# A change to a kernel

A Trainium2 kernel in raw Bass. Each change is traced through the code before it is run; then its result is given, and at the end why.

## The inputs

From the reference program:

~~~python
kernel_name = 'mk_flamingo_gated_d2_seqx_r8_f5a1db'
~~~

The reference program's inputs, by name, type and shape:

~~~text
x: float32 [2, 256, 512]
ctx_4096: float32 [2, 512, 512]
mask_SxS2_bk0: bool [256, 512]
g_xattn: float32 [2]
g_ffn: float32 [2]
L0_xattn_x1_scale: float32 [1]
L0_xattn_x1_zp: float32 [1]
L0_xattn_x2_scale: float32 [1]
L0_xattn_x2_zp: float32 [1]
L0_ffn_W_base: float32 [512, 512]
L0_ffn_b_base: float32 [512]
L0_ffn_enc0: float32 [32, 512]
L0_ffn_enc1: float32 [8, 512]
L0_ffn_coefs0: float32 [3, 512, 32]
L0_ffn_coefs1: float32 [3, 512, 8]
L0_ffn_mask0: bool [3, 512, 32]
L0_ffn_mask1: bool [3, 512, 8]
L1_xattn_w_q: float32 [512, 512]
L1_xattn_w_k: float32 [128, 512]
L1_xattn_w_v: float32 [128, 512]
L1_xattn_w_out: float32 [512, 512]
L1_ffn_w_gate: float32 [1376, 512]
L1_ffn_w_up: float32 [1376, 512]
L1_ffn_w_down: float32 [512, 1376]
~~~

## The kernel

This version passes the check below. Parts that the changes do not touch are left out, as marked.

~~~python
from contextlib import ExitStack
import numpy as np
import concourse.bass as bass
from concourse import mybir
P = 128
B, SQ, SK, D = 2, 256, 512, 512
NT = B * SQ // P
KT = D // P
NH, DH, NG = 32, 16, 8
HG = NH // NG
ST = SK // P
NTERM = 6
KS = NTERM * DH
KM = KS + 3
FF = 1376
FT = -(-FF // P)
FCH = ((0, 512), (512, 512), (1024, FF - 1024))
HALF = 8 * P
NE, R0, R1 = 3, 32, 8
RR = R0 + R1
VW = 32
NCHUNK = NT * NG
NSC = NCHUNK // 4
ROUND = 12582912.0
HIDE = -(2.0 ** 127)
EPS = 1e-5
RSQRT_SEED = 519526879.0
F32, BF16, I32, U8, U32 = (mybir.dt.float32, mybir.dt.bfloat16, mybir.dt.int32, mybir.dt.uint8, mybir.dt.uint32)
ALU = mybir.AluOpType
ACT = mybir.ActivationFunctionType
AX = mybir.AxisListType
LN_PARTS = 6
LAG_T = 11
LAG_PV = 25
PRE = {
# ... lines 36 to 40 left out
POST = {
# ... lines 42 to 48 left out
BEFORE_LAST = {
# ... lines 50 to 56 left out
LAST = {
# ... lines 58 to 65 left out
TERNARY = {
# ... lines 67 to 71 left out
TERNARY_AT = (-8, 14, 36)
PREPARATION = [
    ("warm", 0, 0, 42), ("scalars",), ("warm", 0, 1, 98), ("xstats", 0), ("ln0", 0, 1), ("ln0", 0, 2), ("ln0", 0, 3),
    ("cquant", 0), ("ln0", 0, 4), ("ln0", 0, 5), ("ln0q", 0), ("q1T", 0), ("adapters",), ("csum", 0), ("r", 0),
    ("p", 0), ("vt",), ("ln1", 0, 0), ("ln1", 0, 1), ("ln1", 0, 2), ("ln1", 0, 3), ("ln1", 0, 4), ("xstats", 1),
    ("ln1", 0, 5), ("xstats", 3), ("xstats", 2), ("we",), ("hT", 0, 1), ("k", 0, 0), ("y0", 0, 0), ("bias", 0),
    ("y0", 0, 1), ("ln0", 1, 1), ("ln0", 1, 2), ("y0", 0, 2), ("y0", 0, 3), ("y0up", 0), ("ln2", 0, 0), ("ln2", 0, 1),
    ("k", 0, 1), ("k", 0, 2), ("ln2", 0, 2), ("k", 0, 3), ("ln2", 0, 3), ("v", 0, 0), ("ln0", 1, 3), ("ln2", 0, 4),
    ("ln2", 0, 5), ("ln0", 1, 4), ("hT", 0, 2), ("k", 1, 0), ("ln0", 1, 5), ("ln0q", 1), ("ln0r", 1), ("q", 0, 0),
    ("ln0", 2, 5), ("ksplit", 0), ("q", 0, 1), ("ln0q", 2), ("q", 0, 2), ("q1T", 1), ("q", 0, 3), ("ln0r", 2),
    ("k", 1, 1), ("ln0", 3, 5), ("v", 1, 0), ("v", 0, 1), ("cquant", 1), ("r", 1), ("qsplit", 0), ("v", 0, 2),
    ("ln0q", 3), ("p", 1), ("q1T", 2), ("ln0r", 3), ("mask",), ("v", 0, 3), ("csum", 1), ("k", 1, 2), ("r", 2),
    ("vcopy", 0), ("k", 1, 3), ("v", 1, 1), ("ksplit", 1), ("v", 1, 2), ("p", 2), ("v", 1, 3),
]
EARLY = {
    0: [("q1T", 3), ("vcopy", 1)], 2: [("r", 3)], 7: [("p", 3)],
}
CLAMPED = (2,)
OT_LAG = 5
S_BANKS, T_BANKS = 3, 2
def of_tile(stage, t):
    return (stage[0], t) + stage[1:]
def placed(table):
    return [(at, stage) for at, stages in table.items() for stage in stages]
def fillers():
    f = {}
    def put(at, stage):
        f.setdefault(at, []).append(stage)
    for sc in range(NSC):
        put(16 * sc + LAG_PV + OT_LAG, ("oT", sc))
    for at, stage in placed(EARLY):
        put(at, stage)
    for n in range(1, NT):
        for at, stage in placed(PRE):
            put(32 * (n - 1) + at, of_tile(stage, n))
    for t in range(NT):
        for at, stage in placed((POST, POST, BEFORE_LAST, LAST)[t]):
            put(32 * (t + 1) + at, of_tile(stage, t))
    for w, o in enumerate(TERNARY_AT):
        for at, stage in placed(TERNARY):
            if w or stage[0] != "fload":
                put(o + at, of_tile(stage, w))
    return f
def schedule():
    s = list(PREPARATION)
    f = fillers()
    steps = 4 * NCHUNK
    for j in range(min(f), max(max(f) + 1, steps)):
        if 0 <= j < steps:
            s.append(("s", j))
        if 4 <= j < steps + 4:
            s.append(("negmax", j // 4 - 1, j % 4))
        if (j - LAG_T + 1) % 4 == 0 and 0 <= (j - LAG_T + 1) // 4 < NCHUNK:
            s.append(("m", (j - LAG_T + 1) // 4))
        if 0 <= j - LAG_T < steps:
            s.append(("t", (j - LAG_T) // 4, (j - LAG_T) % 4))
        i = j - LAG_PV
        if i >= 0 and i % 16 < 4 and i // 16 < NSC:
            s.append(("pv", i // 16, i % 16))
        if i >= 4 and i % 16 == 4 and i // 16 < NSC:
            s.append(("oev", i // 16))
        if j == steps + LAG_T:
            s.append(("tail",))
        s += f.get(j, [])
    return s
def drain_stage(use):
    kind = use[0]
    other = {"k": "ksplit", "q": "qsplit", "v": "vcopy", "y0": "y0up", "y1": "y1up", "y2": "y2up", "o": "oev"}
    if kind in other:
        return (other[kind],) + use[1:]
    return {"we": ("we",), "g": ("gu",) + use[1:] + (0,), "u": ("hidden",) + use[1:]}.get(kind, use)
def psum_uses(stages):
    at = {stage: n for n, stage in enumerate(stages)}
    where, count, busy_until = {}, [0] * 8, [-1] * 8
    pool = list(range(8))
    def take(use, now, banks):
        i = min(banks, key=lambda b: busy_until[b])
        assert busy_until[i] < now or use[0] == "we", f"no bank is free for {use}"
        where[use] = (i, count[i])
        count[i] += 1
        busy_until[i] = at[drain_stage(use)]
    for now, stage in enumerate(stages):
        kind = stage[0]
        if kind == "s":
            if stage[1] == 0:
                pool = list(range(S_BANKS + T_BANKS, 8))
            take(stage, now, [stage[1] % S_BANKS])
        elif kind == "t":
            take(stage, now, [S_BANKS + (ST * stage[1] + stage[2]) % T_BANKS])
        elif kind == "m":
            take(stage, now, pool)
        elif kind == "pv" and stage[2] == 0:
            take(("o", stage[1]), now, pool)
        elif kind == "tail":
            pool = list(range(S_BANKS)) + list(range(S_BANKS + T_BANKS, 8))
        elif kind == "we":
            for k in range(KT):
                take(("we", k), now, pool)
        elif kind == "gu":
            take(("g", "u")[stage[3]:][:1] + stage[1:3], now, pool)
        elif kind in ("k", "v", "q", "y0", "y1", "y2"):
            if stage[2] == 0:
                take(stage[:2], now, pool)
        elif kind in ("warm", "vt", "csum", "q1T", "r", "p", "hT", "oT", "aT", "f1T", "f2T", "fscale"):
            take(stage, now, pool)
    return where
def gated_blocks_kernel(nc, x_in, ctx_in, ctxT_in, mask_in, scalars_in, wT_in, bias_in, enc_in, coef_in,
                        cmask_in, dft_in, wqT_in, wkvT_in, woT_in, wg_in, wu_in, wd_in, out):
    SCHEDULE = schedule()
    USE = psum_uses(SCHEDULE)
    ctx = ExitStack()
    with ctx:
        def sb(name, shape, dt):
            return ctx.enter_context(nc.sbuf_tensor(name, shape, dt))
        def sem(name):
            return ctx.enter_context(nc.semaphore(name))
        bank = [ctx.enter_context(nc.psum_tensor(f"bank{i}", [P, 512], F32)) for i in range(8)]
# ... lines 189 to 194 left out
        woT = sb("woT", [P, KT, D], F32)
        vp = sb("vp", [P, B * ST, NG, VW], F32)
        kst = sb("kst", [P, B, NG, SK], BF16)
        qst = sb("qst", [P, 2, NH, P], BF16)
        maskb = sb("maskb", [P, SQ // P, SK], BF16)
        ident_f = sb("ident_f", [P, P], F32)
        ident_b = sb("ident_b", [P, HG, P], BF16)
        ones_f = sb("ones_f", [P, P], F32)
        ones_b = sb("ones_b", [P, P], BF16)
# ... lines 204 to 244 left out
        unround = sb("unround", [P, 2], F32)
        mx = sb("mx", [P, 2, HG], F32)
        mr = sb("mr", [P, HG], F32)
        m3 = sb("m3", [P, 2, HG, 3], BF16)
        rec = sb("rec", [P, HG, 4], F32)
        fs = sb("fs", [P, 2, 12], F32)
        wsum = sb("wsum", [P, 3, 4], F32)
# ... lines 252 to 254 left out
        q_dram = [nc.dram_tensor(f"q_parts{t}", (3, DH, NH * P), BF16, kind="Internal").ap() for t in range(NT)]
        k_dram = [nc.dram_tensor(f"k_parts{b}", (3, DH, NG * SK), BF16, kind="Internal").ap() for b in range(B)]
# ... lines 257 to 260 left out
        ld_ctx0 = [sem(f"ctx0_loaded{k}") for k in range(KT)]
        ld_ctx1 = sem("ctx1_loaded")
        ld_ctxT = [sem(f"ctxT_loaded{b}") for b in range(B)]
        ld_ffn = [sem(f"ffn_loaded{w}") for w in range(3)]
        parts_stored = [sem(f"parts_stored{i}") for i in range(3)]
        k_stacked = [sem(f"k_stacked{b}") for b in range(B)]
        q_stacked = [sem(f"q_stacked{t}") for t in range(NT)]
        out_stored = sem("out_stored")
        consts_ready = sem("consts_ready")
        ones_ready = sem("ones_ready")
        kones_ready = sem("kones_ready")
        tanh_ready = sem("tanh_ready")
        scalars_ready = sem("scalars_ready")
        ctx_scaled = sem("ctx_scaled")
        ctx_rounded = sem("ctx_rounded")
        ctx_quantised = sem("ctx_quantised")
        unround_ready = sem("unround_ready")
        h0_ready = sem("h0_ready")
        h0_scaled = sem("h0_scaled")
        h0_rounded = sem("h0_rounded")
        first_added = sem("first_added")
        q1_ready = sem("q1_ready")
        h_ready = sem("h_ready")
        bias_added = sem("bias_added")
        bias_scaled = sem("bias_scaled")
        adapters_ready = sem("adapters_ready")
        mask_ready = sem("mask_ready")
        float_copied = sem("float_copied")
        remainder_ready = sem("remainder_ready")
        part2_ready = sem("part2_ready")
        part3_ready = sem("part3_ready")
        negmax_step = sem("negmax_step")
        negmax_ready = sem("negmax_ready")
        pv_done = sem("pv_done")
        hq_ready = sem("hq_ready")
        gate_squared = sem("gate_squared")
        hid_q_ready = sem("hid_q_ready")
        abs_done = sem("abs_done")
        dve_wsum = sem("wsum_ready")
        wscale_ready = sem("wscale_ready")
        w_scaled = sem("w_scaled")
        w_clamped = sem("w_clamped")
        ternary_ready = sem("ternary_ready")
        dve_step = sem("dve_step")
        pool_step = sem("pool_step")
        def free_bank(pe, use):
            i, before = USE[use]
            if before:
                pe.wait_ge(drained[i], before)
            return bank[i]
        def bank_at(pe, use, k):
            return free_bank(pe, use) if k == 0 else bank[USE[use][0]]
        def fill(use):
            return filled[USE[use][0]]
        def drain(use):
            return drained[USE[use][0]]
        def wait_filled(eng, use):
            i, before = USE[use]
            eng.wait_ge(filled[i], before + 1)
            return bank[i]
        def wait_drained(eng, use):
            i, before = USE[use]
            eng.wait_ge(drained[i], before + 1)
        def tb(t):
            return t // (SQ // P), t % (SQ // P)
        WFF = ((wg_in, KT * FF), (wu_in, KT * FF), (wd_in, FT * D))
        def piece(w, i):
            n = WFF[w][1] // 4
            return slice(i * n, (i + 1) * n)
        HT_ORDER = [s for s in SCHEDULE if s[0] == "hT"]
        HT_READER = {s: (("y0", s[1]) if s[2] == 1 else ("q", s[1])) for s in HT_ORDER}
        LN_H = [s for s in SCHEDULE if s[0] in ("ln1", "ln2") and s[2] == LN_PARTS - 1]
        SPLITS = [s for s in SCHEDULE if s[0] in ("ksplit", "qsplit")]
        block = ctx.enter_context(nc.Block())
        @block.sync
        def _(sp):
            sp.dma_start(x[:, 0, :], x_in[:, 0, :]).then_inc(ld_x[0], 16)
            for k in range(KT):
                sp.dma_start(ctx_n[:, 0, k], ctx_in[0, :, k]).then_inc(ld_ctx0[k], 16)
            sp.dma_start(coef, coef_in).then_inc(ld_coef, 16)
            sp.dma_start(cmask, cmask_in).then_inc(ld_coef, 16)
            sp.dma_start(dft, dft_in).then_inc(ld_dft, 16)
            sp.dma_start(enc, enc_in).then_inc(ld_enc, 16)
            sp.dma_start(wT[:, :, :], wT_in).then_inc(ld_wT, 16)
            sp.dma_start(bias[:, :], bias_in.partition_broadcast(P)).then_inc(ld_bias, 16)
            sp.dma_start(ctx_T[:, 0], ctxT_in[0]).then_inc(ld_ctxT[0], 16)
            sp.dma_start(wkvT, wkvT_in).then_inc(ld_wkv, 16)
            for t in range(1, NT):
                sp.dma_start(x[:, t, :], x_in[:, t, :]).then_inc(ld_x[t], 16)
            sp.dma_start(wqT[:, :, :], wqT_in).then_inc(ld_wq, 16)
            sp.dma_start(mask_u8, mask_in).then_inc(ld_mask, 16)
            sp.dma_start(ctx_T[:, 1], ctxT_in[1]).then_inc(ld_ctxT[1], 16)
            sp.dma_start(ctx_n[:, 1], ctx_in[1]).then_inc(ld_ctx1, 16)
            sp.dma_start(stage_w[:, 0:WFF[0][1]], WFF[0][0]).then_inc(ld_ffn[0], 16)
            sp.dma_start(woT[:, :, :], woT_in).then_inc(ld_wo, 16)
            for stage in SCHEDULE:
                kind = stage[0]
                if kind in ("ksplit", "qsplit"):
                    n, i = SPLITS.index(stage), stage[1]
                    dram, done = (k_dram[i], k_stacked[i]) if kind == "ksplit" else (q_dram[i], q_stacked[i])
                    for part in range(3):
                        if part == 0:
                            wait_drained(sp, (kind[0], i))
                        else:
                            sp.wait_ge((part2_ready, part3_ready)[part - 1], n + 1)
                        sp.dma_start(dram[part].rearrange("d (g n) -> g d n", g=NG),
                                     parts[:, part, :]).then_inc(parts_stored[part], 16)
                    if kind == "qsplit" and i >= 2:
                        wait_filled(sp, ("t", NG * (i - 2) + NG - 1, ST - 1))
                    if kind == "qsplit" and i == 1:
                        wait_filled(sp, ("we", KT - 1))
                        sp.wait_ge(mask_ready, SQ // P)
                    if kind == "ksplit":
                        for part in range(3):
                            sp.wait_ge(parts_stored[part], 16 * (n + 1))
                        for term, count in ((0, 3), (3, 2), (5, 1)):
                            sp.dma_start(kst[term * DH:(term + count) * DH, i, :, :],
                                         dram[0:count].rearrange("a d n -> (a d) n")).then_inc(done, 16)
                    else:
                        for part, (term, count) in enumerate(((0, 3), (3, 2), (5, 1))):
                            sp.wait_ge(parts_stored[part], 16 * (n + 1))
                            rows = dram[part]
                            src = bass.AP(tensor=rows.tensor, offset=rows.offset, ap=[[0, count]] + [list(a) for a in rows.ap])
                            sp.dma_start(qst[term * DH:(term + count) * DH, i % 2, :, :], src).then_inc(done, 16)
                elif kind == "y2up":
# ... lines 386 to 390 left out
        def _(pool):
# ... lines 392 to 396 left out
            pool.wait_ge(pool_step, 1)
            nc.gpsimd.affine_select(out=ident_f[:, :], in_=ident_f[:, :], compare_op=ALU.not_equal, fill=1.0, base=0,
                                    pattern=[[-1, P]], channel_multiplier=1).then_inc(pool_step, 1)
            pool.wait_ge(pool_step, 2)
            nc.gpsimd.tensor_copy(ident_b[:, 0, :], ident_f[:, :]).then_inc(consts_ready, 1)
            nc.gpsimd.tensor_copy(ident_b[:, 1, :], ident_f[:, :]).then_inc(consts_ready, 1)
            pool.wait_ge(consts_ready, 2)
            nc.gpsimd.tensor_copy(ident_b[:, 2:4, :].rearrange("p a b -> p (a b)").bitcast(U32),
                                  ident_b[:, 0:2, :].rearrange("p a b -> p (a b)").bitcast(U32)).then_inc(pool_step, 1)
            pool.wait_ge(pool_step, 3)
            for stage in SCHEDULE:
                kind = stage[0]
                if kind == "scalars":
# ... lines 410 to 414 left out
                    pool.wait_ge(kones_ready, 2)
                elif kind == "r" and stage[1]:
                    n = stage[1]
                    wait_drained(pool, ("csum", n // (SQ // P)))
                    pool.wait_ge(h0_ready, n)
                    nc.gpsimd.tensor_tensor(x[:, n, :], x[:, n, :], h2[:, :], ALU.add).then_inc(first_added, 1)
                elif kind == "p" and stage[1]:
                    n = stage[1]
                    wait_drained(pool, stage)
                    pool.wait_ge(first_added, 2 * n - 1)
                    nc.gpsimd.tensor_tensor(x[:, n, :], x[:, n, :], product[:, :], ALU.add).then_inc(first_added, 1)
                elif kind == "bias":
                    n = stage[1]
                    pool.wait_ge(h_ready, LN_H.index(("ln1", n, LN_PARTS - 1)) + 1)
                    pool.wait_ge(bias_scaled, 1)
                    if n:
                        pool.wait_ge(first_added, 2 * n)
                    else:
                        wait_drained(pool, ("p", 0))
                    nc.gpsimd.tensor_tensor(x[:, n, :], x[:, n, :], bias[:, :], ALU.add).then_inc(bias_added, 1)
# ... lines 435 to 438 left out
                elif kind == "fround":
# ... lines 440 to 443 left out
                    nc.gpsimd.tensor_scalar(stage_w[:, piece(w, i)], stage_w[:, piece(w, i)], wscale[:, w:w + 1], ROUND,
                                            ALU.mult, ALU.add).then_inc(w_scaled, 1)
                elif kind == "fternary" and stage[2] in CLAMPED:
                    w, i = stage[1:]
                    pool.wait_ge(w_clamped, len(CLAMPED) * w + CLAMPED.index(i) + 1)
                    nc.gpsimd.tensor_scalar(tern[w][:, piece(w, i)], stage_w[:, piece(w, i)], -ROUND, 1.0,
                                            ALU.add, ALU.mult).then_inc(ternary_ready, 1)
        @block.tensor
        def _(pe):
            mm, tr = nc.tensor.matmul, nc.tensor.transpose
            for stage in SCHEDULE:
                kind, t = stage[0], (stage[1] if len(stage) > 1 else 0)
                b, nt = tb(t)
                if kind == "warm":
                    pe.wait_ge(ones_ready, 2)
                    o = free_bank(pe, stage)
                    for n in range(stage[3]):
                        i = mm(o[:, 0:P], ones_b[:, :], ones_b[:, :], start=True, stop=True)
                        if n >= stage[3] - 2:
                            i.then_inc((fill(stage), drain(stage))[n - stage[3] + 2], 1)
                elif kind == "vt":
                    pe.wait_ge(adapters_ready, 1)
                    pe.wait_ge(ld_dft, 16)
                    o = free_bank(pe, stage)
                    for k in range(KT):
                        i = mm(o[0:RR, :], coef[:, k, 0, :], dft[:, k, :], start=(k == 0), stop=(k == KT - 1))
                    i.then_inc(fill(stage), 1)
                elif kind == "we":
                    pe.wait_ge(ld_enc, 16)
                    wait_drained(pe, ("vt",))
                    for k in range(KT):
                        o = free_bank(pe, ("we", k))
                        mm(o[:, :], enc[:, k * P:(k + 1) * P], vt_sb[:, :], start=True,
                           stop=True).then_inc(fill(("we", k)), 1)
                elif kind == "csum":
                    pe.wait_ge(ctx_quantised, KT * (t + 1))
                    o = free_bank(pe, stage)
                    for k in range(KT):
                        i = mm(o[:, :], ones_b[:, :], q2[:, t, k, :], start=(k == 0), stop=(k == KT - 1))
                    i.then_inc(fill(stage), 1)
                elif kind == "q1T":
                    pe.wait_ge(consts_ready, 1)
                    pe.wait_ge(q1_ready, t + 1)
                    o = free_bank(pe, stage)[:, 0:256].bitcast(BF16)
                    for k in range(KT):
                        i = tr(o[:, k * P:(k + 1) * P], q1[:, k * P:(k + 1) * P], ident_b[:, 0, :])
                    i.then_inc(fill(stage), 1)
                elif kind == "r":
                    wait_drained(pe, ("q1T", t))
                    o = free_bank(pe, stage)
                    for k in range(KT):
                        i = mm(o[:, 0:1], q1T[:, k, :], ones_b[:, 0:1], start=(k == 0), stop=(k == KT - 1))
                    i.then_inc(fill(stage), 1)
                elif kind == "p":
                    wait_drained(pe, ("q1T", t))
                    pe.wait_ge(ctx_quantised, KT * (b + 1))
                    o = free_bank(pe, stage)
                    for k in range(KT):
                        i = mm(o[:, :], q1T[:, k, :], q2[:, b, k, :], start=(k == 0), stop=(k == KT - 1))
                    i.then_inc(fill(stage), 1)
                elif kind == "hT":
                    pe.wait_ge(h_ready, HT_ORDER.index(stage) + 1)
                    o = free_bank(pe, stage)
                    for k in range(KT):
                        i = tr(o[:, k * P:(k + 1) * P], h[:, k * P:(k + 1) * P], ident_f[:, :])
                    i.then_inc(fill(stage), 1)
                elif kind == "y0":
                    k = stage[2]
# ... lines 512 to 514 left out
                    if t == 0:
                        wait_drained(pe, ("we", k))
                    i = mm(o[:, :], hT[:, k, :], wT[:, k, :], start=(k == 0), stop=(k == KT - 1))
                    if k == KT - 1:
                        i.then_inc(fill(("y0", t)), 1)
                elif kind == "q":
                    c = stage[2]
# ... lines 522 to 525 left out
                    for k in range(KT):
                        i = mm(o[:, c * P:(c + 1) * P], wqT[:, k, c * P:(c + 1) * P], hT[:, k, :],
                               start=(k == 0), stop=(k == KT - 1))
                    if c == KT - 1:
                        i.then_inc(fill(("q", t)), 1)
                elif kind == "k":
                    k = stage[2]
                    o = bank_at(pe, ("k", t), k)
                    if k == 0:
                        pe.wait_ge(ld_wkv, 16)
                        pe.wait_ge(ld_ctxT[t], 16)
                    i = mm(o[:, :], wkvT[:, 0, k, :], ctx_T[:, t, k, :], start=(k == 0), stop=(k == KT - 1))
                    if k == KT - 1:
                        i.then_inc(fill(("k", t)), 1)
                elif kind == "v":
                    c = stage[2]
                    o = bank_at(pe, ("v", t), c)
                    for k in range(KT):
                        i = mm(o[:, c * P:(c + 1) * P], ctx_T[:, t, k, c * P:(c + 1) * P], wkvT[:, 1, k, :],
                               start=(k == 0), stop=(k == KT - 1))
                    if c == ST - 1:
                        i.then_inc(fill(("v", t)), 1)
                elif kind == "fscale":
                    pe.wait_ge(dve_wsum, t + 1)
                    o = free_bank(pe, stage)
                    mm(o[:, 0:1], ones_f[:, :], wtot[:, t:t + 1], start=True, stop=True).then_inc(fill(stage), 1)
                elif kind == "s":
                    j = stage[1]
                    tile, g, hh = j // 32, j // 4 % NG, j % 4
                    if j % 32 == 0:
                        pe.wait_ge(q_stacked[tile], 16 * 3)
                        pe.wait_ge(k_stacked[tb(tile)[0]], 16 * 3)
                    o = free_bank(pe, stage)
                    mm(o[:, :], qst[0:KS, tile % 2, g * HG + hh, :], kst[0:KS, tb(tile)[0], g, :], start=True,
                       stop=True).then_inc(fill(stage), 1)
                elif kind == "m":
                    c = stage[1]
                    pe.wait_ge(negmax_ready, c + 1)
                    o = free_bank(pe, stage)
                    for hh in range(HG):
                        i = mm(o[KS:KM, hh * P:(hh + 1) * P], m3[:, c % 2, hh, :], ident_b[:, 0, :], start=True, stop=True)
                    i.then_inc(fill(stage), 1)
                elif kind == "t":
                    c, s = stage[1:]
                    tile, g = c // NG, c % NG
                    b, nt = tb(tile)
                    if s == 0:
                        wait_drained(pe, ("m", c))
                        if c == 0:
                            pe.wait_ge(kones_ready, 2)
                            pe.wait_ge(pool_step, 3)
                            pe.wait_ge(mask_ready, SQ // P)
                    o = free_bank(pe, stage)
                    mm(o[:, :], kst[0:KM, b, g, s * P:(s + 1) * P],
                       qst[0:KM, tile % 2, g * HG:(g + 1) * HG, :], start=True, stop=False)
                    mm(o[:, :], maskb[:, nt, s * P:(s + 1) * P], ident_b[:, :, :], start=False,
                       stop=True).then_inc(fill(stage), 1)
                elif kind == "pv":
                    sc, s = stage[1:]
                    b = tb(sc // 2)[0]
                    if s == 0:
                        wait_drained(pe, ("v", b))
                        o = free_bank(pe, ("o", sc))
                    o = bank[USE[("o", sc)][0]]
                    wait_drained(pe, ("t", 4 * sc + 3, s))
                    for gi in range(4):
                        i = mm(o[gi * VW:(gi + 1) * VW, :], vp[:, b * ST + s, (sc % 2) * 4 + gi, :], pt[:, gi, s, :],
                               start=(s == 0), stop=(s == ST - 1))
                    i.then_inc(pv_done if s < ST - 1 else fill(("o", sc)), 1)
                elif kind == "oT":
                    sc = stage[1]
                    wait_drained(pe, ("o", sc))
                    o = free_bank(pe, stage)
                    for hh in range(HG):
                        i = tr(o[:, hh * P:(hh + 1) * P], o_sb[:, hh * P:(hh + 1) * P], ident_f[:, :])
                    i.then_inc(fill(stage), 1)
                elif kind == "aT":
                    half = stage[2]
                    wait_drained(pe, ("oT", 2 * t + half))
                    o = free_bank(pe, stage)
                    for k in range(2 * half, 2 * half + 2):
                        i = tr(o[:, k * P:(k + 1) * P], attn[:, k * P:(k + 1) * P], ident_f[:, :])
                    i.then_inc(fill(stage), 1)
                elif kind == "y1":
                    k = stage[2]
                    o = bank_at(pe, ("y1", t), k)
                    if k % 2 == 0:
                        wait_drained(pe, ("aT", t, k // 2))
                        pe.wait_ge(ld_wo, 16)
                    i = mm(o[:, :], aT[:, k, :], woT[:, k, :], start=(k == 0), stop=(k == KT - 1))
                    if k == KT - 1:
                        i.then_inc(fill(("y1", t)), 1)
                elif kind == "f1T":
                    pe.wait_ge(hq_ready, t + 1)
                    o = free_bank(pe, stage)[:, 0:256].bitcast(BF16)
                    for k in range(KT):
                        i = tr(o[:, k * P:(k + 1) * P], hq[:, k * P:(k + 1) * P], ident_b[:, 0, :])
                    i.then_inc(fill(stage), 1)
                elif kind == "gu":
                    c0, n = FCH[stage[2]]
                    w = stage[3]
                    use = ("gu"[w],) + stage[1:3]
# ... lines 628 to 630 left out
                    for k in range(KT):
                        i = mm(o[:, 0:n], hqT[:, k, :], tern[w][:, k * FF + c0:k * FF + c0 + n], start=(k == 0),
                               stop=(k == KT - 1))
                    i.then_inc(fill(use), 1)
                elif kind == "f2T":
                    k0, k1 = ((0, HALF // P), (HALF // P, FT))[stage[2]]
                    pe.wait_ge(hid_q_ready, 2 * t + stage[2] + 1)
                    o = free_bank(pe, stage)[:, :].bitcast(BF16)
                    for k in range(k0, k1):
                        i = tr(o[:, (k - k0) * P:(k - k0 + 1) * P], hid_q[:, k * P:(k + 1) * P], ident_b[:, 0, :])
                    i.then_inc(fill(stage), 1)
                elif kind == "y2":
                    o = bank_at(pe, ("y2", t), stage[2])
# ... lines 644 to 647 left out
                    for k in range(*((0, 4), (4, 8), (8, FT))[stage[2]]):
                        i = mm(o[:, :], hid_qT[:, k, :], tern[2][:, k * D:(k + 1) * D], start=(k == 0), stop=(k == FT - 1))
                    if stage[2] == 2:
                        i.then_inc(fill(("y2", t)), 1)
        @block.scalar
        def _(act):
# ... lines 654 to 656 left out
            fn(th[:, :], scr[:, 0:4], ACT.Tanh).then_inc(tanh_ready, 1)
            for stage in SCHEDULE:
                kind, t = stage[0], (stage[1] if len(stage) > 1 else 0)
                if kind == "cquant":
                    act.wait_ge(scalars_ready, 1)
                    for k in range(KT):
                        act.wait_ge(ld_ctx1 if t else ld_ctx0[k], 16)
                        fn(ctx_n[:, t, k, :], ctx_n[:, t, k, :], ACT.Relu, scale=cst[:, RS2:RS2 + 1],
                           bias=scr[:, 7:8]).then_inc(ctx_scaled, 1)
                elif kind == "ln0q" and t:
                    act.wait_ge(h0_ready, t)
                    fn(h0, h0, ACT.Relu, scale=cst[:, RS1:RS1 + 1], bias=scr[:, 6:7]).then_inc(h0_scaled, 1)
                elif kind == "ln0r":
# ... lines 670 to 672 left out
                    fn(q1[:, :], h0, ACT.Identity, bias=unround[:, 1:2]).then_inc(q1_ready, 1)
                elif kind == "r" and t:
                    o = wait_filled(act, stage)
                    if t > 1:
                        wait_drained(act, ("p", t - 1))
                    else:
                        wait_drained(act, ("p", 0))
                    fn(rowt[:, :], o[:, 0:1], ACT.Identity, scale=cst[:, NAZ2:NAZ2 + 1],
                       bias=cst[:, KZZ:KZZ + 1]).then_inc(drain(stage), 1)
                elif kind == "p" and t:
                    o = wait_filled(act, stage)
                    wait_drained(act, ("r", t))
# ... lines 685 to 696 left out
                elif kind == "hT":
                    n = HT_ORDER.index(stage)
                    o = wait_filled(act, stage)
                    if n:
                        wait_filled(act, HT_READER[HT_ORDER[n - 1]])
                    fn(hT[:, :, :], o[:, :].rearrange("p (k n) -> p k n", k=KT), ACT.Copy).then_inc(drain(stage), 1)
                elif kind in ("ksplit", "qsplit"):
                    n = SPLITS.index(stage)
                    use = ("k" if kind == "ksplit" else "q", t)
                    scale = 1.0 if kind == "ksplit" else DH ** -0.5
                    o = wait_filled(act, use)
                    if n:
# ... lines 709 to 715 left out
                elif kind == "vcopy":
                    o = wait_filled(act, ("v", t))
                    act.wait_ge(kones_ready, 2)
                    ov = o[:, :].rearrange("p (s g d) -> p s g d", s=ST, g=NG)
                    fn(vp[:, t * ST:(t + 1) * ST, :, 0:DH], ov, ACT.Copy).then_inc(drain(("v", t)), 1)
                elif kind == "fabs":
                    w, i = stage[1:]
                    act.wait_ge(ld_ffn[w], 16)
                    fn(tern[w][:, piece(w, i)], stage_w[:, piece(w, i)], ACT.Abs,
                       accum_out=wsum[:, w, i:i + 1]).then_inc(abs_done, 1)
                elif kind == "fternary" and stage[2] not in CLAMPED:
                    w, i = stage[1:]
                    act.wait_ge(w_scaled, 4 * w + i + 1)
# ... lines 729 to 732 left out
                elif kind == "m":
                    c = stage[1]
                    o = wait_filled(act, stage)
                    fn(qst[KS:KM, c // NG % 2, c % NG * HG:(c % NG + 1) * HG, :],
                       o[KS:KM, :].rearrange("p (h n) -> p h n", h=HG), ACT.Copy).then_inc(drain(stage), 1)
                elif kind == "t":
                    c, s = stage[1:]
                    o = wait_filled(act, stage)
                    sc = c // 4
                    if sc and c % 4 == 0:
                        if s < ST - 1:
                            act.wait_ge(pv_done, 3 * (sc - 1) + s + 1)
                        else:
                            wait_filled(act, ("o", sc - 1))
                    if c == 0 and s == 0:
                        act.wait_ge(ctx_quantised, B * KT)
                        wait_filled(act, ("k", 1))
# ... lines 750 to 757 left out
                elif kind == "aT":
                    k = slice(2 * stage[2], 2 * stage[2] + 2)
                    o = wait_filled(act, stage)
                    if t:
# ... lines 762 to 764 left out
                elif kind == "f1T":
                    o = wait_filled(act, stage)[:, 0:256].bitcast(BF16)
                    wait_filled(act, ("u", t - 1, 2) if t else ("p", NT - 1))
                    fn(hqT[:, :, :], o.rearrange("p (k n) -> p k n", k=KT), ACT.Copy).then_inc(drain(stage), 1)
                elif kind == "gu" and stage[3] == 0:
                    c0, n = FCH[stage[2]]
                    o = wait_filled(act, ("g",) + stage[1:3])
                    if t and stage[2] == 0:
                        act.wait_ge(hid_q_ready, 2 * t)
                    if t == 0 and stage[2] == 0:
                        wait_filled(act, ("vt",))
                    fn(gate[:, c0:c0 + n], o[:, 0:n], ACT.Relu).then_inc(drain(("g",) + stage[1:3]), 1)
# ... lines 777 to 785 left out
        def _(dve):
            v = nc.vector
            steps, last = [0], {}
            def link(chain, i):
                steps[0] += 1
                last[chain] = steps[0]
                i.then_inc(dve_step, 1)
            def after(chain):
                dve.wait_ge(dve_step, last[chain])
            def norm_part(which, src, dst, k, cols=slice(0, 1), done=None):
                stats, moments, newton = norm[which]
                half, y, u = newton[:, 0, cols], newton[:, 1, cols], newton[:, 2, cols]
# ... lines 798 to 806 left out
                elif k < LN_PARTS - 1:
                    after(which)
                    if cols.stop - cols.start == 1:
                        link(which, v.tensor_scalar(u, y, y, half, ALU.mult, ALU.mult))
                    else:
                        link(which, v.tensor_tensor(u, y, y, ALU.mult))
                        after(which)
                        link(which, v.tensor_tensor(u, u, half, ALU.mult))
                    after(which)
                    link(which, v.scalar_tensor_tensor(out=y, in0=u, scalar=1.5, in1=y, op0=ALU.add, op1=ALU.mult))
                else:
                    after(which)
                    i = v.tensor_scalar(dst, src, moments[:, cols.start, 0:1], newton[:, 1, cols], ALU.subtract, ALU.mult)
                    if done is None:
                        link(which, i)
                    else:
                        i.then_inc(done, 1)
            def before(stage, kind):
                s = [a for a in SCHEDULE[:SCHEDULE.index(stage)] if a[0] == kind]
                return s[-1] if s else None
            link("hidden", v.memset(hid_q[:, FF:FT * P], 0.0))
            after("hidden")
            for stage in SCHEDULE:
                kind, t = stage[0], (stage[1] if len(stage) > 1 else 0)
                b, nt = tb(t)
                if kind == "scalars":
                    dve.wait_ge(ld_scal, 16)
# ... lines 834 to 854 left out
                elif kind == "xstats":
                    dve.wait_ge(ld_x[t], 16)
                    norm_part("ln0", x[:, t, :], None, 0, slice(t, t + 1))
                elif kind == "ln0":
                    k = stage[2]
                    cols = slice(t, t + 1) if t == 0 or k == LN_PARTS - 1 else slice(1, NT)
                    if t and k == LN_PARTS - 1:
                        dve.wait_ge(q1_ready, t)
                    norm_part("ln0", x[:, t, :], h0, k, cols, done=h0_ready if t and k == LN_PARTS - 1 else None)
                elif kind == "ln0r":
                    dve.wait_ge(h0_scaled, t)
                    v.tensor_scalar(h0, h0, 255.0, ROUND, ALU.min, ALU.add).then_inc(h0_rounded, 1)
                elif kind == "ln0q" and t == 0:
                    after("ln0")
                    link("ln0", v.tensor_scalar(h0, h0, cst[:, RS1:RS1 + 1], scr[:, 6:7], ALU.mult, ALU.add))
# ... lines 870 to 887 left out
                elif kind == "csum":
# ... lines 889 to 892 left out
                    wait_drained(dve, stage)
                elif kind == "r" and t == 0:
                    o = wait_filled(dve, stage)
                    v.tensor_scalar(rowt[:, :], o[:, 0:1], cst[:, NAZ2:NAZ2 + 1], cst[:, KZZ:KZZ + 1], ALU.mult,
                                    ALU.add).then_inc(drain(stage), 1)
                    wait_drained(dve, stage)
                    link("x", v.scalar_tensor_tensor(out=x[:, t, :], in0=x[:, t, :], scalar=rowt[:, 0:1], in1=h2[:, :],
                                                op0=ALU.add, op1=ALU.add))
                elif kind == "p" and t == 0:
                    o = wait_filled(dve, stage)
                    after("x")
# ... lines 904 to 906 left out
                elif kind in ("ln1", "ln2"):
                    k = stage[2]
                    if k == LN_PARTS - 1 and before(stage, "hT"):
                        wait_filled(dve, before(stage, "hT"))
                    if t and stage[0] == "ln1" and k == 0:
                        dve.wait_ge(first_added, 2 * t)
                    norm_part("pre", x[:, t, :], h[:, :], k, done=h_ready)
                elif kind == "bias" and t == 0:
                    dve.wait_ge(ld_bias, 16)
                    v.tensor_scalar(bias[:, :], bias[:, :], th[:, 2:3], None, ALU.mult).then_inc(bias_scaled, 1)
# ... lines 917 to 922 left out
                elif kind in ("ksplit", "qsplit"):
                    n = SPLITS.index(stage)
                    dve.wait_ge(float_copied, n + 1)
                    wait_drained(dve, (kind[0], t))
# ... lines 927 to 929 left out
                elif kind == "mask":
                    dve.wait_ge(ld_mask, 16)
                    for i in range(SQ // P):
                        v.tensor_scalar(maskb[:, i, :], mask_u8[:, i, :], -1.0, -HIDE, ALU.add, ALU.mult).then_inc(mask_ready, 1)
                    dve.wait_ge(mask_ready, SQ // P)
                elif kind == "s":
# ... lines 936 to 942 left out
                elif kind == "negmax":
# ... lines 944 to 958 left out
                    if k == 3:
                        i = v.tensor_tensor(m3[:, c % 2, :, 2], mr[:, :], m3[:, c % 2, :, 1], ALU.subtract)
                    i.then_inc(negmax_step if k < 3 else negmax_ready, 1)
                elif kind == "oT":
                    sc = stage[1]
                    ov = wait_filled(dve, stage)[:, :].rearrange("p (h g s) -> p h g s", h=HG, g=4)
                    if sc >= 2:
                        wait_filled(dve, ("aT", sc // 2 - 1, sc % 2))
# ... lines 967 to 976 left out
                elif kind == "ln3":
# ... lines 978 to 997 left out
                    else:
                        after("post")
                        link("post", v.tensor_scalar(h2[:, :], h2[:, :], f[:, 2:3], ROUND, ALU.mult, ALU.add))
                        wait_filled(dve, ("f1T", t - 1) if t else ("q1T", NT - 1))
                        after("post")
                        v.tensor_scalar(hq[:, :], h2[:, :], ROUND + 127, ROUND, ALU.min, ALU.subtract).then_inc(hq_ready, 1)
# ... lines 1004 to 1074 left out
def inverse_transform():
    j = np.arange(D)
    m = np.empty((D, D))
    m[0] = 1 / np.sqrt(D)
    for k in range(1, (D - 1) // 2 + 1):
        m[2 * k - 1] = np.sqrt(2 / D) * np.cos(2 * np.pi * k * j / D)
        m[2 * k] = np.sqrt(2 / D) * np.sin(2 * np.pi * k * j / D)
    m[D - 1] = (-1.0) ** j / np.sqrt(D)
    return (0.5 * m).astype(np.float32)
def rows_on_partitions(a):
    return a.reshape(-1, P, a.shape[-1]).transpose(1, 0, 2)
def kernel(**inputs):
# ... lines 1087 to 1116 left out
    t = {k: nc.dram_tensor(f"in_{k}", v.shape, mybir.dt.from_np(v.dtype), kind="ExternalInput").ap()
         for k, v in arrays.items()}
    out = nc.dram_tensor("out", (B * SQ, D), F32, kind="ExternalOutput").ap()
# ... lines 1120 to 1125 left out
~~~

## The check

Each version is built for the chip and then run in the instruction-level simulator with its race detector on. The run must end, and the outputs must be finite and agree with the reference within bounds. A version can fail by a data race, a semaphore race, a deadlock, NaN or inf, wrong values, a read of memory that it has not written, or a refusal by the build. The simulator fills memory that was never written with NaN and refuses most reads of bytes that still belong to an earlier tile.

## Change 1, to the kernel above

~~~diff
--- before.py
+++ after.py
@@ -117,14 +117,21 @@
     f = fillers()
     steps = 4 * NCHUNK
     for j in range(min(f), max(max(f) + 1, steps)):
+        i = j - LAG_T
+        pair = 0 <= i < steps and i % 2 == 1
+        halved = pair and j < steps
+        if pair:
+            s += [("t", i // 4, i % 4 - 1), ("t", i // 4, i % 4)]
+        if halved:
+            s.append(("hide", i // 4, i % 4 // 2, 0))
         if 0 <= j < steps:
             s.append(("s", j))
+        if halved:
+            s.append(("hide", i // 4, i % 4 // 2, 1))
         if 4 <= j < steps + 4:
             s.append(("negmax", j // 4 - 1, j % 4))
         if (j - LAG_T + 1) % 4 == 0 and 0 <= (j - LAG_T + 1) // 4 < NCHUNK:
             s.append(("m", (j - LAG_T + 1) // 4))
-        if 0 <= j - LAG_T < steps:
-            s.append(("t", (j - LAG_T) // 4, (j - LAG_T) % 4))
         i = j - LAG_PV
         if i >= 0 and i % 16 < 4 and i // 16 < NSC:
             s.append(("pv", i // 16, i % 16))
@@ -327,6 +334,7 @@
         def piece(w, i):
             n = WFF[w][1] // 4
             return slice(i * n, (i + 1) * n)
+        HALVED = {("t", s[1], 2 * s[2] + i) for s in SCHEDULE if s[0] == "hide" for i in range(2)}
         HT_ORDER = [s for s in SCHEDULE if s[0] == "hT"]
         HT_READER = {s: (("y0", s[1]) if s[2] == 1 else ("q", s[1])) for s in HT_ORDER}
         LN_H = [s for s in SCHEDULE if s[0] in ("ln1", "ln2") and s[2] == LN_PARTS - 1]
@@ -578,8 +586,19 @@
                     o = free_bank(pe, stage)
                     mm(o[:, :], kst[0:KM, b, g, s * P:(s + 1) * P],
                        qst[0:KM, tile % 2, g * HG:(g + 1) * HG, :], start=True, stop=False)
-                    mm(o[:, :], maskb[:, nt, s * P:(s + 1) * P], ident_b[:, :, :], start=False,
-                       stop=True).then_inc(fill(stage), 1)
+                    if stage not in HALVED:
+                        mm(o[:, :], maskb[:, nt, s * P:(s + 1) * P], ident_b[:, :, :], start=False,
+                           stop=True).then_inc(fill(stage), 1)
+                elif kind == "hide":
+                    c, pair, turn = stage[1:]
+                    nt = tb(c // NG)[1]
+                    for rows in range(2):
+                        s = 2 * pair + (rows + turn) % 2
+                        n = slice(rows * P // 2, (rows + 1) * P // 2)
+                        o = bank[USE[("t", c, s)][0]][:, :].rearrange("p (h n) -> p h n", h=HG)
+                        i = mm(o[:, :, n], maskb[n, nt, s * P:(s + 1) * P], ident_b[n, :, n], start=False, stop=(turn == 1))
+                        if turn:
+                            i.then_inc(fill(("t", c, s)), 1)
                 elif kind == "pv":
                     sc, s = stage[1:]
                     b = tb(sc // 2)[0]
~~~

### Trace

1. The hunks, in order.
 - `schedule()`: `t` stages are emitted two at a time, when `i = j - LAG_T` is odd, before `("s", j)`. Where `j < steps`, `("hide", c, pair, 0)` and `("hide", c, pair, 1)` stand on either side of `("s", j)`. The old single `t` after `m` is gone.
 - `HALVED`: the set of `t` stages whose mask product is split.
 - PE branches: `t` omits its mask matmul and its fill increment for `HALVED` stages. A new `hide` branch touches banks 3 and 4, `maskb`, `ident_b` and `fill(("t", c, s))`.

2. Coverage of `t` stages. The first pair is i=1 at j=12: `t(0,0)`, `t(0,1)`. i=3 at j=14 gives `t(0,2)`, `t(0,3)`. A middle pair, i=21 at j=32, gives `t(5,0)`, `t(5,1)`. The last is i=127 at j=138. Is every index 0..127 emitted? The pairs cover (0,1), ..., (126,127), each once. `BEFORE_LAST` and `LAST` put stages at 32*(t+1)+at, but those tables are left out. `("tail",)` at j=139 was already needed after `t` 127 in the old order, where `t` 127 stood at j=138, so the loop reaches j=138.

3. Bounds of the halving. j is even for odd i, so the last halved pair is j=126, i=115, `t(28,2)`, `t(28,3)`. From j=128 (i=117, `t(29,0)`, `t(29,1)`) no `s` exists, `halved` is false, and the `stage not in HALVED` branch keeps the full mask matmul. `i % 4 // 2` is 0 for 1 and 1 for 3, and `2 * s[2] + i` gives slots {0,1} or {2,3}. Names agree.

4. Does the bank allocator still accept the schedule? `t` takes `S_BANKS + (4c+s) % 2`: slot 0 in bank 3, slot 1 in bank 4. `busy_until` is the stage's own index, because `drain_stage` returns `use` for `t`, so two successive uses of a bank have strictly increasing indices. Pool users keep their relative order; `hide` takes nothing and only shifts indices. `min` over `busy_until` therefore chooses as before. At `tail`, all `t` and `s` stages lie behind.

5. Fill counts. For c=0, pair=0, turn 0: rows=0 gives s=0 with partitions 0:64 into bank 3; rows=1 gives s=1 with 64:128 into bank 4. Turn 1: rows=0 gives s=(0+1)%2=1, partitions 0:64, bank 4, increment; rows=1 gives s=0, partitions 64:128, bank 3, increment. Each bank gets both halves and exactly one increment. `wait_filled` expects `before + 1`, which holds with one increment per use.

6. Operands. `maskb[n, nt, s*P:(s+1)*P]` is [64,128] bf16 and `ident_b[n, :, n]` is [64,4,64] with the same start partition, 0 or 64, a legal row position. The output `[128,4,64]` has 256 fp32 columns, steps of 128, inside one bank. Values: for query q in `n`, only partition q of the identity is nonzero, and it lies in the same half; the other half would contribute zero. Every (key, head, query) receives its mask term once, and `HIDE` is unchanged. `nt = tb(c // NG)[1]` equals the old `tb(tile)[1]`.

7. Written bits. `mm(... start=True, stop=False)` of `t` writes all 512 columns on 128 partitions of bank 3; the next `t` does so in bank 4. The Trainium skill's PSUM page says a start clears only its own bank, so the second start does not harm the first sum. All four `hide` matmuls add where the bit is set.

8. `stop`. In bank 3, columns 0:64 of each head last saw `stop=False`; only columns 64:128 saw `stop=True`. Could the read be wrong? The PSUM page says the last-matmul flag has no observable effect and that a synchronised read inside a group is allowed. This closes for the chip's rules; whether a builder check watches it is not shown.

9. Row tiles. Partitions 0:64 and 64:128 are different row tiles and may run together, which is an error when they write one bank. PE order is `t` (99 rows, bank 3), `t` (bank 4), hide (low, 3), hide (high, 4), `s(j)` (96 rows, banks 0..2), hide (low, 4), hide (high, 3). Neighbours low/high always name different banks. Is high/4 followed by low/4 a clash? `s(j)` stands between them. `qst[0:KS]`, rows 0..95, overlaps both halves, so it cannot share the array with either. low/3 and high/3 are further apart. `t` with 99 rows likewise overlaps both halves before turn 0. After turn 1 come full-row matmuls such as `m` or `pv`, or fillers in other banks.

10. Does the increment on high/3 cover low/3? The tensor-engine page states that matmuls start and complete in program order, and that one increment on the last tile is sound. ACT thus reads bank 3 after all three writes. While high/3 may still run, ACT could only touch bank 4, and its stage order makes it wait for bank 3 first.

11. Waits before the hides. The `t` with s=0, c=0 waits `kones_ready`, `pool_step` 3 and `mask_ready`; it precedes every `hide` on PE. `maskb` is written once by `mask` and `ident_b` is complete at `pool_step` 3. `free_bank` for 3 and 4 is called in `t`, ahead of the hides, so a drained bank is guaranteed.

12. Deadlock: ACT at `t(c,s)` now waits for a `hide` behind `s(j)`. `s(j)` needs the drain of `s(j-3)`, done by DVE at that earlier stage (its lines are left out, but `drain_stage` names `s` itself). DVE up to `s(j-3)` depends on stages before it; the nearest earlier pair is at j-4, needing `s(j-4)` and so `s(j-7)`. The chain goes strictly backwards.
 At j=32, `s(32)` also waits `q_stacked[1]`, fed by `qsplit` 1. ACT reaches `t(5,0)` in stage order after the fillers of j≤31. `of_tile` places `PRE` for tile 1 at `at`, whose table is left out; the old order also had ACT's j=32 `t` stage ahead of j=32 fillers with its PE matmul behind `s(32)`, so `qsplit` 1 had to be earlier already. For `qsplit` 2, SP waits `t(7,3)`, filled at j=42, well before `s(64)`.

13. `m` and `pv`. `m(c)` is at j=4c+10, before `t(c,0)` at 4c+12. `m(c+1)` at 4c+14 follows both the pair and its hides on PE, so ACT can finish `t(c,2)`, `t(c,3)` before it needs `m(c+1)`. `pv(sc,0)` at 16sc+25 needs `t(4sc+3,0)`, issued at 16sc+24; slots 2 and 3, at 16sc+26, precede `pv(sc,2)` at 16sc+27.
 ACT's reuse of `pt` for s=0,1 at 16sc+12 needs `pv` of sc-1 at 16sc+9 and 16sc+10; s=3 at 16sc+14 needs 16sc+12. All lie earlier on PE.

14. Buffer reuse of `qst`: SP's wait on the filled count of `t(8(i-2)+7, 3)` now meets a later matmul than the one reading `qst`, and in-order completion covers the read. ACT's `m` copy writes the other group's columns, rows 96:99, ordered as before through `negmax_ready` and the fill.

15. Weighing. No fault was found in indices, counts, order or values. The riskiest new access is the pair of row halves adding into one bank, closed by the alternating `(rows + turn) % 2` and by `s(j)` lying between the turns. The remaining doubts are how a detector models row tiles and the half-covered `stop`. The forecast is a pass.

Verdict before the run: it passes the check (chance of passing: 77 in 100).

### Result

The version failed with a data race.

~~~text
PsumBankConflict: PSUM bank conflict (core 0): PE WRITE(bank4) and the earlier PE WRITE(bank4) both use PSUM bank 4, partitions 0-31, and nothing orders them: the earlier instruction is PE instruction #301 and engine PE is only synchronized with PE instructions through #296. PSUM collision: two Tensor Engine matmuls from different row tiles (stationary operands at SBUF partitions 64 and 0, tiling mode 64x128) write the same PSUM bank quadrant (partitions 0-127 and 0-127) without ordering. The PE array runs different row tiles of one tiling mode concurrently; on trn2 this is NRT error 1004 (PSUM_COLLISION) at 4 or more fp32 columns per matmul and silently wrong sums at 1-2 columns.
Prior Instruction I-636 :  PE Matmult out=[dt.float32@bank4_set+64:[[512, 128], [128, 4], [1, 64]]] in=[dt.bfloat16@ident_b_set+32832:[[512, 64], [128, 4], [1, 64]], dt.bfloat16@maskb_set+65664:[[1024, 64], [1, 128]]] start_tensor_calc=False stop_tensor_calc=False tile_size=(64, 128) tile_position=(64, 0) 
Current Instruction I-639 :  PE Matmult out=[dt.float32@bank4_set:[[512, 128], [128, 4], [1, 64]]] in=[dt.bfloat16@ident_b_set:[[512, 64], [128, 4], [1, 64]], dt.bfloat16@maskb_set+128:[[1024, 64], [1, 128]]] start_tensor_calc=False stop_tensor_calc=True tile_size=(64, 128) tile_position=(0, 0)  update:S[psum_filled4]++1
~~~

## Trying a fix

The message sets PE write I-636 (#301, position (64, 0)) against PE write I-639 (position (0, 0)), both in mode 64x128 on bank 4. They are the `hide` matmuls on `maskb[n, ...]`: turn 0 with rows=1 gives s=1, partitions 64:128; turn 1 with rows=0 gives s=1, partitions 0:64. Only `("s", j)` stands between them, and step 9 took its 96 rows for an order. It supplies none: PE is synchronised only through #296. Bank 3 has the same slip, low half in turn 0 and high half in turn 1. A repair that keeps both row halves adding into one bank must supply completion of both turn 0 writes before turn 1. A semaphore raised by those two matmuls and awaited at the start of turn 1 does so, keeps the halves paired in different banks and leaves `s(j)` between the turns.

~~~diff
--- before.py
+++ after.py
@@ -297,4 +297,5 @@
         part2_ready = sem("part2_ready")
         part3_ready = sem("part3_ready")
+        half_hidden = sem("half_hidden")
         negmax_step = sem("negmax_step")
         negmax_ready = sem("negmax_ready")
@@ -593,4 +594,6 @@
                     c, pair, turn = stage[1:]
                     nt = tb(c // NG)[1]
+                    if turn:
+                        pe.wait_ge(half_hidden, 4 * c + 2 * pair + 2)
                     for rows in range(2):
                         s = 2 * pair + (rows + turn) % 2
@@ -598,6 +601,5 @@
                         o = bank[USE[("t", c, s)][0]][:, :].rearrange("p (h n) -> p h n", h=HG)
                         i = mm(o[:, :, n], maskb[n, nt, s * P:(s + 1) * P], ident_b[n, :, n], start=False, stop=(turn == 1))
-                        if turn:
-                            i.then_inc(fill(("t", c, s)), 1)
+                        i.then_inc(fill(("t", c, s)) if turn else half_hidden, 1)
                 elif kind == "pv":
                     sc, s = stage[1:]
~~~

Each halved pair adds two, and pairs run without a gap from (0,0) to (28,1), so turn 1 waits for `4 * c + 2 * pair + 2` and the last target is 116. Both producers precede the wait on PE, so it cannot deadlock, and the next increments come after it. Fill counts stay as they were. One more semaphore is needed. The remaining risk is a later fault that the first hid, such as the half-covered `stop` when ACT reads. A pass is likely. Chance of passing: 86 in 100.

The patched version passed the check.

The run confirms that waiting on `half_hidden` between the turns clears the check. It also shows that neither the half-covered `stop` nor a hidden second fault fails it; the patched version was not run on a chip. The patch cures the fault for both banks. PE now starts nothing behind the wait until both turn 0 writes have completed. No other printed place needs mending.

## Why change 1 failed

The deciding rule is in the message and on the Trainium skill's PSUM page: software must synchronise TensorE writes from different row tiles into one bank. Before the change, one full-row mask matmul per `t` stage protected these lines. Overlapping writes of this kind raise error 1004 on a chip. Whether the 96-row `s` matmul would keep them apart there was not run, so harm on a chip is unclear.

The trace in hindsight. Step 9 reached the right pair, high/4 then low/4, and then closed it wrongly: "`qst[0:KS]`, rows 0..95, overlaps both halves, so it cannot share the array with either." That assumed an intervening matmul on overlapping rows counts as synchronisation, while the PSUM page leaves the ordering to software. The printed `hide` branch of the failing version has no `wait_ge`, and its turn 0 increments nothing. The waits in `("s", j)` concern earlier work, so none of them covers turn 0's writes.

Step 9 also passed over low/3 and high/3 as "further apart". They are the same unordered kind and would likely be reported next (not run).

Step 10's program-order argument supports one increment as a sign that earlier matmuls are complete. It does not stop row tiles from overlapping while they write.

Step 15 named the correct risk but rested on step 9's closure. Its doubt about "how a detector models row tiles" was the deciding question and was left open. Its other doubt, the half-covered `stop`, proved harmless in the check: the patched version keeps it and passes.

To carry over. When matmuls from different row tiles of one tiling mode write the same PSUM bank and quadrant, whether they accumulate or not, look for a wait or an explicit drain between them that covers the completion of the earlier write. Do not accept queue order or an intervening matmul in its place.
